# A change to a kernel

A Trainium2 kernel in raw Bass. Each change is traced through the code before it is run; then its result is given, and at the end why.

## The inputs

From the reference program:

~~~python
kernel_name = 'mk_xattn_seq_d1_seqx_r2_0a0028'
~~~

The reference program's inputs, by name, type and shape:

~~~text
x: float32 [16, 512, 512]
ctx_1024: float32 [16, 77, 512]
L0_xattn_Wq: float32 [512, 512]
L0_xattn_bq: float32 [512]
L0_xattn_Wk: float32 [512, 512]
L0_xattn_bk: float32 [512]
L0_xattn_Wv: float32 [512, 512]
L0_xattn_bv: float32 [512]
L0_xattn_Wo: float32 [512, 512]
L0_xattn_bo: float32 [512]
L0_xattn_ln_gamma: float32 [512]
L0_xattn_ln_beta: float32 [512]
~~~

## The kernel

This version passes the check below. Parts that the changes do not touch are left out, as marked.

~~~python
from contextlib import ExitStack
import concourse.bass as bass
from concourse import mybir
F32 = mybir.dt.float32
F32R = mybir.dt.float32r
ALU = mybir.AluOpType
ACT = mybir.ActivationFunctionType
AX_X = mybir.AxisListType.X
P = 128
D = 512
KC = D // P
DK = 32
HC = P // DK
NCH = D // P
HALF = 2 * HC
KP = 3 * DK
PAIR = 2 * NCH
EPS = 1e-5
# ... lines 19 to 21 left out
LAG_PV = 4
# ... lines 23 to 26 left out
LAG_STORE = 11
# ... lines 28 to 30 left out
class Slot:
    def __init__(self, u, k):
        self.u, self.k = u, k
    def back(self, lag):
        return Slot(self.u, self.k - lag)
    def over(self, d, plus=0, times=1):
        return self.u * (PAIR // d * times) + (self.k // d + plus) * times
    def valid(self, n):
        return not isinstance(self.u, int) or 0 <= PAIR * self.u + self.k < n
    def is_first(self):
        return isinstance(self.u, int) and PAIR * self.u + self.k == 0
def at_least(engine, sem, value):
    if not isinstance(value, int) or value > 0:
        engine.wait_ge(sem, value)
def all_at_least(engine, *waits):
    for _, value in waits:
        if not isinstance(value, int):
            engine.compute_val(value)
    for sem, value in waits:
        at_least(engine, sem, value)
def v_tiles(B, S2):
    return [(r, min(P, B * S2 - r)) for r in range(0, B * S2, P)]
def v_products(nc, keep, bank, parts, r, m):
    (cxh, cxl), wvh, wvl = parts, keep["wvh"], keep["wvl"]
    for kc in range(KC):
        for n, (x, w) in enumerate(((cxh, wvh), (cxh, wvl), (cxl, wvh))):
            last = nc.tensor.matmul(bank[0:m, :], x[:, kc, r:r + m], w[:, kc, :],
                                    start=(kc == 0 and n == 0), stop=(kc == KC - 1 and n == 2))
    return last
def project_context(nc, a, keep, kh_dram, kl_dram, v_dram, B, S2):
# ... lines 61 to 66 left out
    PK = 2 * NT
# ... lines 68 to 71 left out
    with ExitStack() as ctx:
        def sb(name, shape, dt):
            return ctx.enter_context(nc.sbuf_tensor(name, shape, dt))
        def sem(name):
            return ctx.enter_context(nc.semaphore(name))
        cx = sb("cx", [P, CX, NK], F32)
        cx1 = [sb(n, [P, KC, N1], F32R) for n in ("cx1h", "cx1l")]
        cx2 = keep["cx2"]
        w_raw = [sb(f"w_raw{i}", [P, KC, D], F32) for i in range(2)]
        wkh, wkl = sb("wkh", [P, KC, D], F32R), sb("wkl", [P, KC, D], F32R)
        kth, ktl = sb("kth", [P, 2, NK], F32R), sb("ktl", [P, 2, NK], F32R)
        bk_col = sb("bk_col", [P, KC], F32)
        pk = [ctx.enter_context(nc.psum_tensor(f"pk{i}", [P, D], F32)) for i in range(PK)]
        pv = [ctx.enter_context(nc.psum_tensor(f"pvv{i}", [P, D], F32)) for i in range(2)]
        wk_in, cx_in = ([sem(f"{n}_in{i}") for i in range(KC)] for n in ("wk", "cx"))
        biases_in, wv_in, wq_in = (sem(n) for n in ("biases_in", "wv_in", "wq_in"))
        kv_high, kv_low, q_high, q_low = (sem(n) for n in ("kv_high", "kv_low", "wq_high", "wq_low"))
        k_summed, k_high_out, k_low_out = sem("k_summed"), sem("k_high_out"), sem("k_low_out")
        k_stored = [sem(f"k_stored{i}") for i in range(2)]
        sel_ready = sem("sel_ready")
# ... lines 92 to 97 left out
        with nc.Block() as block:
            @block.sync
            def _(sp):
# ... lines 101 to 133 left out
                src = kh_dram.rearrange("(c j d) (b k) -> b j d c k", j=HC, d=DK, k=S2)[0]
                for j in range(HC):
                    sp.dma_start(keep["kb0"][DK * j:DK * (j + 1), :, S2 * j:S2 * (j + 1)].bitcast(F32),
                                 src[j]).then_inc(keep["kb_in"][0], 16)
                for i, (r, n) in enumerate(tiles_v):
# ... lines 139 to 141 left out
            def _(act):
                def high(part, signal):
                    raw, hi, _ = part
                    nc.scalar.copy(hi, raw).then_inc(signal, 1)
                def k_high(i):
# ... lines 147 to 150 left out
                    nc.scalar.activation(kth[:, c % 2, lo:hi], pk[i % PK][:, 0:hi - lo], ACT.Identity,
                                         bias=bk_col[:, c:c + 1]).then_inc(k_high_out, 1)
                def x_high(n):
                    act.wait_ge(xt_in[n % 2], 16 * (n // 2 + 1))
                    nc.scalar.copy(xh[:, 0, n, :], xt[:, n % 2, :]).then_inc(xh_ready, 1)
# ... lines 156 to 177 left out
            def _(dve):
                def low(i):
                    raw, hi, lo = first[i]
                    dve.wait_ge(kv_high, i + 1)
                    nc.vector.tensor_tensor(lo, raw, hi.bitcast(F32), ALU.subtract).then_inc(kv_low, 1)
                def k_low(i):
# ... lines 184 to 187 left out
                    nc.vector.scalar_tensor_tensor(
                        out=ktl[:, c % 2, lo:hi], in0=pk[i % PK][:, 0:hi - lo], scalar=bk_col[:, c:c + 1],
                        in1=kth[:, c % 2, lo:hi].bitcast(F32), op0=ALU.add, op1=ALU.subtract).then_inc(k_low_out, 1)
# ... lines 191 to 199 left out
                for i, (r, n) in enumerate(tiles_v):
# ... lines 201 to 203 left out
                    nc.vector.tensor_tensor(y[0:n, i % 4, :], pv[i % 2][0:n, :], bv_row[0:n, :],
                                            ALU.add).then_inc(v_out, 1)
            @block.gpsimd
            def _(pool):
# ... lines 208 to 215 left out
                def x_low(n):
                    pool.wait_ge(xh_ready, n + 1)
                    nc.gpsimd.tensor_tensor(xl[:, 0, n, :], xt[:, n % 2, :], xh[:, 0, n, :].bitcast(F32),
                                            ALU.subtract).then_inc(xl_ready, 1)
                x_low(0)
                x_low(1)
                for i, (raw, hi, lo) in enumerate(second):
                    pool.wait_ge(q_high, i + 1)
                    nc.gpsimd.tensor_tensor(lo, raw, hi.bitcast(F32), ALU.subtract).then_inc(q_low, 1)
# ... lines 225 to 227 left out
            def _(pe):
                def k_products(i, kc):
                    c, lo, hi = tiles_k[i]
                    (cxh, cxl), at = (cx1, lo) if hi <= N1 else (cx2, lo - N1)
                    for n, (w, x) in enumerate(((wkh, cxh), (wkh, cxl), (wkl, cxh))):
                        last = nc.tensor.matmul(pk[i % PK][:, 0:hi - lo], w[:, kc, P * c:P * (c + 1)],
                                                x[:, kc, at:at + hi - lo],
                                                start=(kc == 0 and n == 0), stop=(kc == KC - 1 and n == 2))
                    if kc == KC - 1:
                        last.then_inc(k_summed, 1)
# ... lines 238 to 247 left out
                for i, (r, m) in enumerate(tiles_v):
# ... lines 249 to 251 left out
def attend(nc, a, keep, kh_dram, kl_dram, v_dram, out, B, S, S2):
    NG = B * NCH
    QT = S // P
    NM = B * QT
    NS = NM - QT
    assert QT == NCH and B % 2 == 0
    SCALE = float(DK) ** -0.5
    QI = 3 * DK
    KR = QI + 1
    QB = S // DK
# ... lines 262 to 269 left out
    assert VT <= V_FIRST + len(V_SLOTS) and max(V_SLOTS) < LAG_PV
    xt_dram = a["x_t"].rearrange("b (c p) s -> (b c) p s", p=P)
    x_dram = a["x"].rearrange("b (t p) d -> (b t) p d", p=P)
    out_dram = out.rearrange("b (t p) d -> (b t) p d", p=P)
    with ExitStack() as ctx:
        def sb(name, shape, dt):
            return ctx.enter_context(nc.sbuf_tensor(name, shape, dt))
        def psum(name):
            return ctx.enter_context(nc.psum_tensor(name, [P, 512], F32))
        def sem(name):
            return ctx.enter_context(nc.semaphore(name))
        qh, ql = (sb(n, [P, 2, 2, S], F32R) for n in ("qh", "ql"))
        z = sb("z", [P, 2, HC, 2, S], F32R)
        ks = sb("ks", [P, 2, NCH * HC, S2], F32R)
        kb = [keep["kb0"], sb("kb1", [P, NCH, HC * S2], F32R)]
        vb = sb("vb", [P, 2, D], F32)
        nm, nmt = sb("nm", [P, QT, DK], F32), sb("nmt", [P, 2, QT, DK], F32)
        prob = sb("prob", [P, HC, S], F32)
        part = sb("part", [KP, HC * QB], F32)
        rec = sb("rec", [P, QB], F32)
        rden = sb("rden", [P, S], F32)
        cx = sb("cxt", [P, 2, S], F32)
        xn = sb("xn", [P, 2, D], F32)
        gamma, beta, bo = (sb(n, [P, D], F32) for n in ("gamma_row", "beta_row", "bo_row"))
# ... lines 294 to 300 stand in the diff
        xn_in = [sem(f"xn_in{i}") for i in range(2)]
        kb_in = keep["kb_in"]
        ks_in = [sem(f"ks_in{i}") for i in range(2)]
        vb_in = [sem(f"vb_in{i}") for i in range(2)]
        wo_in = [sem(f"wo_in{i}") for i in range(2)]
        z_in = [sem(f"z_in{i}") for i in range(2)]
        mx_in = [sem(f"mx_in{i}") for i in range(2)]
        stored = [sem(f"stored{i}") for i in range(4)]
        rows_in = sem("rows_in")
        x_last_in = [sem(f"x_last_in{t}") for t in range(QT)]
        q_summed, a_summed, s_summed, pv_summed, o_summed = (
            sem(n) for n in ("q_summed", "a_summed", "s_summed", "pv_summed", "o_summed"))
        wo_high, qh_ready, prob_ready, ch_ready, normed = (
            sem(n) for n in ("wo_high", "qh_ready", "prob_ready", "ch_ready", "normed"))
        max_turned, part_ready, rec_ready = (sem(n) for n in ("max_turned", "part_ready", "rec_ready"))
# ... lines 316 to 331 stand in the diff
            return y[:, m.k % 4, :]
        def last_batch_chunk(g, lag):
            if isinstance(g.u, int) and 0 <= PAIR * g.u + g.k - lag - (NG - NCH) < NCH:
                return PAIR * g.u + g.k - lag - (NG - NCH)
            return None
        def by_act(c):
            return isinstance(c.u, int) and 0 <= PAIR * c.u + c.k < 4
        def last_tile(n):
            if isinstance(n.u, int) and 0 <= PAIR * n.u + n.k - NG < QT:
                return PAIR * n.u + n.k - NG
            return None
        def v_in_slot(g):
            if not isinstance(g.u, int):
                return []
            return [V_FIRST + n for n, k in enumerate(V_SLOTS[:VT - V_FIRST]) if k == PAIR * g.u + g.k]
        def wo_in_slot(g):
            for half in range(2):
                if g.back(WO_SLOTS[half]).is_first():
# ... lines 350 to 356 stand in the diff
                    slot(Slot(u, k))
# ... lines 358 to 364 stand in the diff
        @block.sync
        def _(sp):
            def load_kb(b):
                i = b.k // NCH % 2
                all_at_least(sp, (a_summed, b.over(NCH, -1, NCH * QT)))
                src = kh_dram[b.over(NCH)]
                for j in range(HC):
                    sp.dma_start(kb[i][DK * j:DK * (j + 1), :, S2 * j:S2 * (j + 1)].bitcast(F32),
                                 src.rearrange("(c j d) k -> j d c k", j=HC, d=DK)[j]).then_inc(kb_in[i], 16)
            def load_ks(b):
                i = b.k // NCH % 2
                all_at_least(sp, (s_summed, b.over(NCH, -1, NCH * HC)))
                for part, src in enumerate((kh_dram, kl_dram, kh_dram)):
                    sp.dma_start(ks[DK * part:DK * (part + 1), i, :, :].bitcast(F32),
                                 src[b.over(NCH)].rearrange("(h d) k -> d h k", d=DK)).then_inc(ks_in[i], 16)
            def load_v(b):
                i = b.k // NCH % 2
                if isinstance(b.u, int) and b.u == 0:
                    tiles = range(-(-S2 // P) if b.is_first() else VT)
                    for j in range(min(4, len(tiles))):
                        sp.wait_ge(v_stored[j], 16 * len(tiles[j::4]))
# ... lines 386 to 390 left out
            for n in range(KC, -LAG_LOAD_X):
                load_xt(Slot(0, n))
            def load_wo(kc):
# ... lines 394 to 396 left out
                sp.dma_start(xn[:, kc % 2, :], a["Wo"][P * kc:P * (kc + 1), :]).then_inc(wo_in[kc % 2], 16)
            for kc in range(2):
                load_wo(kc)
            def load_maxima(c):
                i = c.k // 2 % 2
                all_at_least(sp, (max_turned, c.over(2, 1)))
                row = z[QI:KR, i, :, :, :].bitcast(F32).rearrange("o j c (t b r) -> o (j c) t b r", t=QT, r=DK)
                for b in range(P // DK):
                    sp.dma_start(row[:, :, :, b, :], nmt[DK * b:DK * b + HALF, i, :, :]).then_inc(mx_in[i], 16)
            def slot(g):
# ... lines 407 to 411 left out
                    load_v(g.back(2))
                if g.k % NCH == 1 and g.back(1 - NCH).valid(NG):
                    if g.back(1).is_first():
                        sp.wait_ge(kb1_zeroed, 1)
                    load_kb(g.back(1 - NCH))
                if g.back(LAG_STORE).valid(NS):
                    store(g.back(LAG_STORE))
                if g.k % 2 == 1 and g.back(1).valid(NG):
                    c = g.back(1)
                    i = c.k // 2 % 2
                    all_at_least(sp, (qh_ready, c.over(1, 2)), (ql_ready, c.over(1, 2)),
                                 (s_summed, c.over(2, -1, HALF)))
                    for part, src in enumerate((qh, qh, ql)):
                        for j in range(HC if part == 2 or not by_act(c) else 0):
                            sp.dma_start(z[DK * part:DK * (part + 1), i, j, :, :].bitcast(F32),
                                         src[DK * j:DK * (j + 1), i, :, :].bitcast(F32)).then_inc(z_in[i], 16)
                if g.back(WO_SLOTS[0] + 1).is_first():
                    load_wo(2)
                    load_wo(3)
            def store(m):
# ... lines 432 to 444 stand in the diff
        @block.tensor
        def _(pe):
            def project_q(g, kc):
                i, c = g.k // NCH % 2, g.k % NCH
                if kc == 0:
                    if c == 0:
                        pe.wait_ge(xh_ready, g.over(NCH, 1, KC))
                        pe.wait_ge(xl_ready, g.over(NCH, 1, KC))
                    at_least(pe, ql_ready, g.over(1))
                for n, (w, x) in enumerate(((wqh, xh), (wqh, xl), (wql, xh))):
                    last = nc.tensor.matmul(p_q[:], w[:, kc, P * c:P * (c + 1)], x[:, i, kc, :],
                                            start=(kc == 0 and n == 0), stop=(kc == KC - 1 and n == 2))
                if kc == KC - 1:
                    last.then_inc(q_summed, 1)
            def rowmax_scores(g, t):
                if t == 0:
                    pe.wait_ge(qh_ready, g.over(1, 1))
                    if g.k % NCH == 0:
                        pe.wait_ge(kb_in[g.k // NCH % 2], g.over(PAIR, 1, 16 * KB_DMAS))
                if t < 2:
                    at_least(pe, max_ready, g.over(1, -1, QT) + t + 3)
                else:
                    pe.wait_ge(max_ready, g.over(1, 0, QT) + t - 1)
                nc.tensor.matmul(p_a[t % 2][:, 0:HC * S2], qh[:, g.k // 2 % 2, g.k % 2, P * t:P * (t + 1)],
                                 kb[g.k // NCH % 2][:, g.k % NCH, :], start=True, stop=True).then_inc(a_summed, 1)
            def scores(g, j):
                i, h = g.k // 2 % 2, HC * (g.k % NCH) + j
                if j == 0:
# ... lines 473 to 476 left out
                    if g.k % NCH == 0:
                        pe.wait_ge(ks_in[g.k // NCH % 2], g.over(PAIR, 1, 16 * KS_DMAS))
                at_least(pe, prob_ready, g.over(1, 0, HC) + j - 1)
                nc.tensor.matmul(p_s[j % 2][0:S2, :], ks[0:KR, g.k // NCH % 2, h, :], z[0:KR, i, j, g.k % 2, :],
                                 start=True, stop=True).then_inc(s_summed, 1)
            def values(g):
                pe.wait_ge(prob_ready, g.over(1, 1, HC))
                if g.k % NCH == 0:
                    pe.wait_ge(vb_in[g.k // NCH % 2], g.over(PAIR, 1, 16))
# ... lines 486 to 488 left out
                for j in range(HC):
                    h = HC * (g.k % NCH) + j
                    nc.tensor.matmul(p_v[DK * j:DK * (j + 1), :], vb[0:S2, g.k // NCH % 2, DK * h:DK * (h + 1)],
                                     prob[0:S2, j, :], start=True, stop=True)
            def sums(g):
                pe.wait_ge(part_ready, g.over(1, 1))
                at_least(pe, rec_ready, g.over(1))
                for j in range(HC):
                    last = nc.tensor.matmul(p_den[DK * j:DK * (j + 1), 0:QB], sel[:], part[:, QB * j:QB * (j + 1)],
                                            start=True, stop=True)
                last.then_inc(pv_summed, 1)
            def project_out(m, kc):
                i, t = m.k // QT % 2, m.k % QT
                if kc == 0:
# ... lines 503 to 505 left out
                    if t == 0:
                        pe.wait_ge(ch_ready, m.over(QT, 1, KC))
                        pe.wait_ge(cl_ready, m.over(QT, 1, KC))
                    at_least(pe, y_ready, m.over(1))
                for n, (x, w) in enumerate(((ch, woh), (ch, wol), (cl, woh))):
                    last = nc.tensor.matmul(p_o[:], x[:, i, kc, P * t:P * (t + 1)], w[:, kc, :],
                                            start=(kc == 0 and n == 0), stop=(kc == KC - 1 and n == 2))
                if kc == KC - 1:
                    last.then_inc(o_summed, 1)
            def project_last(c):
                pe.wait_ge(ch_ready, NG - NCH + c + 1)
                pe.wait_ge(cl_ready, NG - NCH + c + 1)
                steps = [(t, c) for t in range(QT - 1)]
                if c >= NCH - 2:
                    steps += [(QT - 1, kc) for kc in (range(NCH - 1) if c == NCH - 2 else (c,))]
                for t, kc in steps:
                    bank, left, count = last_banks[t]
                    if kc == 0:
                        pe.wait_ge(left, count)
                    for n, (x, w) in enumerate(((ch, woh), (ch, wol), (cl, woh))):
                        last = nc.tensor.matmul(bank[:], x[:, (B - 1) % 2, kc, P * t:P * (t + 1)], w[:, kc, :],
                                                start=(kc == 0 and n == 0), stop=(kc == KC - 1 and n == 2))
                    if kc == KC - 1:
                        last.then_inc(o_summed, 1)
# ... lines 530 to 533 left out
            def slot(g):
                s, v, o = g.back(LAG_SCORE), g.back(LAG_PV), g.back(LAG_OUT)
# ... lines 536 to 549 left out
                for kc in range(KC):
                    if kc == 2 and not g.valid(NG):
                        sums(v)
                    if o.valid(NS):
# ... lines 554 to 562 left out
                c = last_batch_chunk(g, LAG_PV + 1)
                if c is not None:
                    project_last(c)
            run(pe, slot)
            project_last(NCH - 1)
        @block.scalar
        def _(act):
            def exp(g, j):
                act.wait_ge(s_summed, g.over(1, 0, HC) + j + 1)
# ... lines 572 to 576 left out
                nc.scalar.activation(prob[0:S2, j, :], p_s[j % 2][0:S2, :], ACT.Exp, scale=SCALE).then_inc(prob_ready, 1)
            def split_x_high(n):
# ... lines 579 to 582 left out
                nc.scalar.copy(xh[:, i, n.k % KC, :], xt[:, n.k % 2, :]).then_inc(xh_ready, 1)
            def q_high(g):
                i = g.k // 2 % 2
                act.wait_ge(q_summed, g.over(1, 1))
                at_least(act, a_summed, g.over(1, -3, QT))
                if g.k % 2 == 0:
                    at_least(act, z_in[i], g.over(4, 0, 16 * Z_DMAS))
                nc.scalar.activation(qh[:, i, g.k % 2, :], p_q[:], ACT.Identity,
                                     bias=bq_col[:, g.k % NCH:g.k % NCH + 1]).then_inc(qh_ready, 1)
            def ctx_high(g):
                i = g.k // NCH % 2
                act.wait_ge(cx_ready, g.over(1, 1))
                if g.is_first():
                    act.wait_ge(v_summed, VT)
                if g.k % NCH == 0:
                    at_least(act, o_summed, g.over(NCH, -1, QT))
                nc.scalar.copy(ch[:, i, g.k % NCH, :], cx[:, g.k % 2, :]).then_inc(ch_ready, 1)
            def square(m):
                i = m.k % 4
                act.wait_ge(y_ready, m.over(1, 1))
                nc.scalar.activation(xn[:, m.k % 2, :], y[:, i, :], ACT.Square, bias=ysum[:, i, :], scale=-float(D),
                                     accum_out=ssd[:, i, :]).then_inc(squared, 1)
            def load_residual(m):
# ... lines 606 to 608 left out
                all_at_least(act, (squared, m.over(1, -1)))
                act.dma_start(xn[:, m.k % 2, :], x_dram[m.over(1)]).then_inc(xn_in[m.k % 2], 16)
# ... lines 611 to 613 left out
            def load_last(t):
# ... lines 615 to 619 left out
                act.dma_start(x_last[t], x_dram[NS + t]).then_inc(x_last_in[t], 16)
            def normalize(m):
                i = m.k % 4
                act.wait_ge(nmr_ready, m.over(1, 1))
                nc.scalar.activation(rows(m), rows(m), ACT.Identity, bias=nmr[:, i, :],
                                     scale=rstd[:, i, :]).then_inc(normed, 1)
# ... lines 626 to 630 left out
            def split_wo_high(kc):
                act.wait_ge(wo_in[kc % 2], 16 * (kc // 2 + 1))
                act.wait_ge(v_summed, VT)
                nc.scalar.copy(keep["woh"][:, kc, :], xn[:, kc % 2, :]).then_inc(wo_high, 1)
            act.wait_ge(keep["bq_in"], 16)
            def slot(g):
                s, v, m, n = g.back(LAG_SCORE), g.back(LAG_PV), g.back(LAG_NORM), g.back(LAG_SPLIT)
# ... lines 638 to 642 left out
                if m.valid(NS):
                    square(m)
                if g.back(LAG_NORM - 2).valid(NS):
# ... lines 646 to 649 left out
                if g.k % 2 == 1 and by_act(g.back(1)):
                    i = g.k // 2 % 2
                    act.wait_ge(qh_ready, g.over(1, 1))
                    for part in range(2):
                        for j in range(HC):
                            act.dma_start(z[DK * part:DK * (part + 1), i, j, :, :].bitcast(F32),
                                          qh[DK * j:DK * (j + 1), i, :, :].bitcast(F32)).then_inc(z_in[i], 16)
                if v.valid(NG):
                    ctx_high(v)
                if g.back(LAG_NORMALIZE).valid(NS):
                    normalize(g.back(LAG_NORMALIZE))
                if g.is_first():
                    split_x_high(Slot(0, KC))
                if n.valid(NG):
                    split_x_high(n)
                if g.back(LAG_LOAD_X).valid(NG):
                    load_xt(g.back(LAG_LOAD_X))
                t = last_tile(g.back(LAG_LOAD_X))
                if t is not None and t < QT - 1:
                    load_last(t)
                if last_tile(g.back(-1)) == 0:
                    load_last(QT - 1)
                for kc in wo_in_slot(g):
                    split_wo_high(kc)
                for i in v_in_slot(g):
                    store_v(i)
# ... lines 676 to 686 stand in the diff
            dve.wait_ge(const_dve, 1)
            dve.wait_ge(keep["bq_in"], 16)
            def add_residual(m):
                i = m.k % 4
                dve.wait_ge(o_summed, m.over(1, 1))
                dve.wait_ge(xb_ready, m.over(1, 1))
                at_least(dve, stored[i], m.over(4, 0, 16))
                nc.vector.scalar_tensor_tensor(out=y[:, i, :], in0=p_o[:], scalar=0.0, in1=xn[:, m.k % 2, :],
                                               op0=ALU.add, op1=ALU.add,
                                               accum_out=ysum[:, i, :]).then_inc(y_ready, 1)
            def sum_keys(g):
                dve.wait_ge(prob_ready, g.over(1, 1, HC))
                at_least(dve, pv_summed, g.over(1))
                nc.vector.tensor_reduce(part[:], prob[0:KP, :, :].rearrange("p h (i r) -> p (h i) r", r=DK),
                                        AX_X, ALU.add, apply_transpose=True).then_inc(part_ready, 1)
            def invert_sums(g):
                dve.wait_ge(pv_summed, g.over(1, 1))
                at_least(dve, rden_ready, g.over(1))
                nc.vector.reciprocal(rec[:], p_den[:, 0:QB]).then_inc(rec_ready, 1)
                dve.wait_ge(rec_ready, g.over(1, 1))
# ... lines 707 to 717 stand in the diff
                nc.vector.tensor_scalar(ve[:, i, :], ssd[:, i, :], 1.0 / D ** 3, EPS, ALU.mult, ALU.add).then_inc(ve_ready, 1)
            def minus_mean_over_std(m):
                i = m.k % 4
                dve.wait_ge(rstd_ready, m.over(1, 1))
                nc.vector.tensor_scalar(nmr[:, i, :], ysum[:, i, :], rstd[:, i, :], -1.0 / D, ALU.mult,
                                        ALU.mult).then_inc(nmr_ready, 1)
            def divide(g):
                i = g.k % 2
                dve.wait_ge(rden_ready, g.over(1, 1))
# ... lines 727 to 737 stand in the diff
                if g.k % 2 == 0:
                    at_least(dve, z_in[i], g.over(4, 0, 16 * Z_DMAS))
                nc.vector.scalar_tensor_tensor(
                    out=ql[:, i, g.k % 2, :], in0=p_q[:], scalar=bq_col[:, g.k % NCH:g.k % NCH + 1],
                    in1=qh[:, i, g.k % 2, :].bitcast(F32), op0=ALU.add, op1=ALU.subtract).then_inc(ql_ready, 1)
            def row_maxima(g, t):
                dve.wait_ge(a_summed, g.over(1, 0, QT) + t + 1)
                if t == 0 and g.k % 2 == 0:
                    at_least(dve, max_turned, g.over(2))
                nc.vector.tensor_reduce(nm[:, t, g.k % 2:HALF:2],
                                        p_a[t % 2][:, 0:HC * S2].rearrange("p (h k) -> p h k", k=S2),
                                        AX_X, ALU.max, negate=True).then_inc(max_ready, 1)
            def add_bv(i):
                dve.wait_ge(v_summed, i + 1)
                dve.wait_ge(v_stored[i % 4], 16 * (i // 4))
                n = tiles_v[i][1]
                nc.vector.tensor_tensor(y[0:n, i % 4, :], p_vp[i % 2][0:n, :], bv_row[0:n, :],
                                        ALU.add).then_inc(v_out, 1)
            def turn_maxima(g):
                i = g.k // 2 % 2
                dve.wait_ge(max_ready, g.over(1, 1, QT))
                at_least(dve, mx_in[i], g.over(4, 0, 16 * MX_DMAS))
                nc.vector.transpose(nmt[:, i, :, :], nm[:]).then_inc(max_turned, 1)
            def slot(g):
                v, m = g.back(LAG_PV), g.back(LAG_NORM)
                if m.valid(NS) and not g.valid(NG):
                    add_residual(m)
                if v.valid(NG):
                    sum_keys(v)
                if g.back(LAG_NORMALIZE).valid(NS):
                    minus_mean_over_std(g.back(LAG_NORMALIZE))
                if m.valid(NS) and g.valid(NG):
                    add_residual(m)
                if g.valid(NG):
                    q_low(g)
                if v.valid(NG):
                    invert_sums(v)
                    divide(v)
                if m.valid(NS):
                    variance_of_squares(m)
                tiles = v_in_slot(g)
                if g.valid(NG):
                    for t in range(QT):
                        row_maxima(g, t)
                        if tiles and t == 1:
                            add_bv(tiles[0])
                    if g.k % 2 == 1:
# ... lines 785 to 822 stand in the diff
            pool.wait_ge(kb1_zeroed, 1)
            nc.gpsimd.memset(ks[QI:KR, :, :, :].bitcast(F32), 1.0).then_inc(const_pool, 1)
            pool.wait_ge(const_pool, 1)
            nc.gpsimd.memset(prob[DK * 2:KP, :, :], 0.0).then_inc(const_pool, 1)
            pool.wait_ge(const_pool, 2)
            def split_x_low(n):
                i = n.k // KC % 2
                pool.wait_ge(xh_ready, n.over(1, 1))
                nc.gpsimd.tensor_tensor(xl[:, i, n.k % KC, :], xt[:, n.k % 2, :],
                                        xh[:, i, n.k % KC, :].bitcast(F32), ALU.subtract).then_inc(xl_ready, 1)
            def inverse_std(m):
                i = m.k % 4
                pool.wait_ge(ve_ready, m.over(1, 1))
                nc.gpsimd.tensor_tensor(rstd[:, i, :], ve[:, i, :], minus_half[:], ALU.pow).then_inc(rstd_ready, 1)
            def scale(m):
                pool.wait_ge(normed, m.over(1, 1))
                nc.gpsimd.tensor_tensor(rows(m), rows(m), gamma[:], ALU.mult).then_inc(scaled, 1)
            def shift(m):
                pool.wait_ge(scaled, m.over(1, 1))
                nc.gpsimd.tensor_tensor(rows(m), rows(m), beta[:], ALU.add).then_inc(y_done, 1)
            def ctx_low(g):
                i = g.k // NCH % 2
                pool.wait_ge(ch_ready, g.over(1, 1))
                nc.gpsimd.tensor_tensor(cl[:, i, g.k % NCH, :], cx[:, g.k % 2, :],
                                        ch[:, i, g.k % NCH, :].bitcast(F32), ALU.subtract).then_inc(cl_ready, 1)
            def add_bo(m):
                if m.is_first():
                    pool.wait_ge(rows_in, 48)
                pool.wait_ge(xn_in[m.k % 2], m.over(2, 1, 16))
                nc.gpsimd.tensor_tensor(xn[:, m.k % 2, :], xn[:, m.k % 2, :], bo[:], ALU.add).then_inc(xb_ready, 1)
            def add_bo_last(t):
                pool.wait_ge(x_last_in[t], 16)
                nc.gpsimd.tensor_tensor(x_last[t], x_last[t], bo[:], ALU.add).then_inc(xb_last_ready, 1)
            def slot(g):
                v, m, n, b = g.back(LAG_PV), g.back(LAG_NORM), g.back(LAG_SPLIT), g.back(LAG_NORM - 1)
                if g.back(LAG_SCALE).valid(NS):
                    scale(g.back(LAG_SCALE))
                    shift(g.back(LAG_SCALE))
                if b.valid(NS):
                    add_bo(b)
                if v.valid(NG):
                    ctx_low(v)
                if m.valid(NS):
                    inverse_std(m)
                if g.is_first():
                    split_x_low(Slot(0, KC))
                if n.valid(NG):
                    split_x_low(n)
                t = last_tile(g.back(LAG_SPLIT + 1))
                if t is not None and t < QT - 1:
                    add_bo_last(t)
                if last_tile(g) == 0:
                    add_bo_last(QT - 1)
                for kc in wo_in_slot(g):
# ... lines 877 to 899 stand in the diff
    kh_dram = nc.dram_tensor("k_high", (D, B * S2), F32, kind="Internal").ap()
    kl_dram = nc.dram_tensor("k_low", (D, B * S2), F32, kind="Internal").ap()
    v_dram = nc.dram_tensor("v_all", (B, S2, D), F32, kind="Internal").ap()
    with ExitStack() as ctx:
        keep = {n: ctx.enter_context(nc.sbuf_tensor(n, [P, KC, D], F32R)) for n in ("wqh", "wql", "woh", "wol")}
        for n, shape, dt in (("bq_col", [P, KC], F32),
                             ("xt", [P, 2, S], F32),
                             ("xh", [P, 2, KC, S], F32R),
                             ("xl", [P, 2, KC, S], F32R),
                             ("y", [P, 4, D], F32),
                             ("kb0", [P, NCH, HC * S2], F32R),
                             ("bv_row", [P, D], F32),
                             ("sel", [KP, DK], F32), ("minus_half", [P, 1], F32)):
            keep[n] = ctx.enter_context(nc.sbuf_tensor(n, shape, dt))
        keep["wvh"], keep["wvl"] = keep["woh"], keep["wol"]
        n2, part = B * S2 - V_FIRST * P, 2 * KC * S
        assert n2 <= 2 * S
        for n in ("ch", "cl"):
            buffer = ctx.enter_context(nc.sbuf_tensor(n, [P, part], F32R))
            keep[n] = buffer[:].rearrange("p (b c s) -> p b c s", b=2, c=KC)
            keep.setdefault("cx2", []).append(buffer[:, 0:KC * n2].rearrange("p (c n) -> p c n", c=KC))
# ... lines 921 to 926 left out
def kernel(**inputs):
# ... lines 928 to 934 left out
    arrays = {"x": x, "x_t": np.ascontiguousarray(x.transpose(0, 2, 1)),
              "ctx_t": np.ascontiguousarray(context.reshape(-1, D).T)}
# ... lines 937 to 945 left out
~~~

## The check

Each version is built for the chip and then run in the instruction-level simulator with its race detector on. The run must end, and the outputs must be finite and agree with the reference within bounds. A version can fail by a data race, a semaphore race, a deadlock, NaN or inf, wrong values, a read of memory that it has not written, or a refusal by the build. The simulator fills memory that was never written with NaN and refuses most reads of bytes that still belong to an earlier tile.

## Change 1, to the kernel above

~~~diff
--- before.py
+++ after.py
@@ -294,7 +294,7 @@
         stats = sb("stats", [P, 4, 6], F32)
         mv = sb("mv", [P, 4, 2], F32)
         ve, rstd, nmr = (sb(n, [P, 4, 1], F32) for n in ("ve", "rstd", "nmr"))
-        ysum, ssd = (sb(n, [P, 4, 1], F32) for n in ("ysum", "ssd"))
+        ysum, ssd, nmean = (sb(n, [P, 4, 1], F32) for n in ("ysum", "ssd", "nmean"))
         p_q, p_v, p_den, p_o = (psum(n) for n in ("p_q", "p_v", "p_den", "p_o"))
         p_s = [psum(f"p_s{i}") for i in range(2)]
         p_a = [psum(f"p_a{i}") for i in range(2)]
@@ -316,16 +316,16 @@
         squared, const_pool = sem("squared"), sem("const_pool")
         ql_ready, max_ready, rden_ready, cx_ready, y_ready, stats_ready = (
             sem(n) for n in ("ql_ready", "max_ready", "rden_ready", "cx_ready", "y_ready", "stats_ready"))
-        mv_ready, ve_ready, nmr_ready, const_dve, y_last_scaled, y_last_done = (
-            sem(n) for n in ("mv_ready", "ve_ready", "nmr_ready", "const_dve", "y_last_scaled", "y_last_done"))
+        mv_ready, ve_ready, nmr_ready, const_dve, y_last_scaled, y_last_done, nmean_ready, rows_tail = (
+            sem(n) for n in ("mv_ready", "ve_ready", "nmr_ready", "const_dve", "y_last_scaled", "y_last_done", "nmean_ready", "rows_tail"))
         xb_ready, rstd_ready, scaled, y_done, cl_ready, kb1_zeroed, xb_last_ready, wo_low = (
             sem(n) for n in ("xb_ready", "rstd_ready", "scaled", "y_done", "cl_ready", "kb1_zeroed",
                              "xb_last_ready", "wo_low"))
         Z_DMAS, KB_DMAS, KS_DMAS, MX_DMAS = 3 * HC, HC, 3, P // DK
         last_banks = [(p_q, ql_ready, NG), (p_a[0], max_ready, NG * QT), (p_a[1], max_ready, NG * QT),
                       (p_s[0], prob_ready, NG * HC)]
+        gamma_tail, beta_tail = p_s[1], p_den
         x_last = [xt[:, 0, :], xt[:, 1, :], bv_row[:], vb[:, B % 2, :]]
-        ON_POOL = 2
         def rows(m):
             if isinstance(m.u, int) and PAIR * m.u + m.k >= NS:
                 return x_last[m.k % QT]
@@ -350,7 +350,7 @@
                     return [2 * half, 2 * half + 1]
             return []
         p_vp = [p_o, p_v]
-        def run(engine, slot):
+        def run(engine, slot, end=NG + LAG_PV):
             loop_from, loop_to = 2, NG // PAIR - 1
             for u in range(loop_from):
                 for k in range(PAIR):
@@ -358,7 +358,7 @@
             with engine.Fori(loop_from, loop_to) as u:
                 for k in range(PAIR):
                     slot(Slot(u, k))
-            for k in range(PAIR * loop_to, NG + LAG_PV):
+            for k in range(PAIR * loop_to, end):
                 slot(Slot(k // PAIR, k % PAIR))
         kh_dram, kl_dram = (k.rearrange("d (b k) -> b d k", k=S2) for k in (kh_dram, kl_dram))
         block = ctx.enter_context(nc.Block())
@@ -432,13 +432,14 @@
                 all_at_least(sp, (y_done, m.over(1, 1)))
                 sp.dma_start(out_dram[m.over(1)], y[:, m.k % 4, :]).then_inc(stored[m.k % 4], 16)
             run(sp, slot)
-            for m in range(NG + LAG_PV - LAG_STORE, NS):
-                store(Slot(0, m))
-            for t in (0, 2, 1, 3):
-                if t < ON_POOL:
-                    sp.wait_ge(y_done, NS + t + 1)
-                else:
-                    sp.wait_ge(y_last_done, t - ON_POOL + 1)
+            store(Slot(0, NS - 3))
+            for m in (NS - 2, NS - 1):
+                sp.wait_ge(y_last_done, m - NS + 3)
+                sp.dma_start(out_dram[m], y[:, m % 4, :]).then_inc(stored[m % 4], 16)
+            sp.wait_ge(y_done, NS - 1)
+            sp.dma_start(out_dram[NS], x_last[0]).then_inc(stored[0], 16)
+            for n, t in enumerate((2, 3, 1)):
+                sp.wait_ge(y_last_done, n + 3)
                 sp.dma_start(out_dram[NS + t], x_last[t]).then_inc(stored[t], 16)
             for i in range(4):
                 sp.wait_ge(stored[i], 16 * (NM // 4))
@@ -676,11 +677,26 @@
                 if g.back(WO_SLOTS[0]).is_first():
                     for row, src in ((gamma, "ln_gamma"), (beta, "ln_beta"), (bo, "bo")):
                         act.dma_start(row[:], a[src].partition_broadcast(P)).then_inc(rows_in, 16)
-            run(act, slot)
-            normalize(Slot(0, NS - 2))
+            run(act, slot, NG + LAG_PV - 1)
+            def square_last(t):
+                act.wait_ge(y_ready, NS + t + 1)
+                act.wait_ge(ve_ready, NS - 4 + t + 1)
+                nc.scalar.activation(xn[:, t % 2, :], x_last[t], ACT.Square, bias=ysum[:, t, :], scale=-float(D),
+                                     accum_out=ssd[:, t, :]).then_inc(squared, 1)
+            act.wait_ge(prob_ready, NG * HC)
+            nc.scalar.copy(gamma_tail[:], gamma[:]).then_inc(rows_tail, 1)
+            square(Slot(0, NS - 2))
+            normalize(Slot(0, NS - 3))
+            act.wait_ge(rec_ready, NG)
+            nc.scalar.copy(beta_tail[:], beta[:]).then_inc(rows_tail, 1)
+            ctx_high(Slot(0, NG - 1))
             square(Slot(0, NS - 1))
-            for m in range(NS - 1, NS + ON_POOL):
-                normalize(Slot(0, m))
+            square_last(0)
+            square_last(1)
+            square_last(2)
+            normalize(Slot(0, NS))
+            square_last(3)
+            normalize(Slot(0, NS + 1))
         @block.vector
         def _(dve):
             nc.vector.memset(nm[:], 0.0).then_inc(const_dve, 1)
@@ -707,11 +723,6 @@
                 at_least(dve, cx_ready, g.over(1))
                 nc.vector.transpose(rden[:].rearrange("p (i r) -> p i r", r=DK),
                                     rec[:].unsqueeze(2).broadcast_to([P, QB, DK])).then_inc(rden_ready, 1)
-            def variance(m):
-                i = m.k % 4
-                nc.vector.bn_aggr(mv[:, i, :], stats[:, i, :]).then_inc(mv_ready, 1)
-                dve.wait_ge(mv_ready, m.k - NS + 1)
-                nc.vector.tensor_scalar(ve[:, i, :], mv[:, i, 1:2], EPS, None, ALU.add).then_inc(ve_ready, 1)
             def variance_of_squares(m):
                 i = m.k % 4
                 dve.wait_ge(squared, m.over(1, 1))
@@ -727,11 +738,6 @@
                 at_least(dve, ch_ready, g.over(1, -1))
                 at_least(dve, cl_ready, g.over(1, -1))
                 nc.vector.tensor_tensor(cx[:, i, :], p_v[:], rden[:], ALU.mult).then_inc(cx_ready, 1)
-            def mean_over_std(m):
-                i = m.k % 4
-                dve.wait_ge(rstd_ready, m.over(1, 1))
-                nc.vector.scalar_tensor_tensor(out=nmr[:, i, :], in0=mv[:, i, 0:1], scalar=-1.0, in1=rstd[:, i, :],
-                                               op0=ALU.mult, op1=ALU.mult).then_inc(nmr_ready, 1)
             def q_low(g):
                 i = g.k // 2 % 2
                 dve.wait_ge(qh_ready, g.over(1, 1))
@@ -785,38 +791,60 @@
                         turn_maxima(g)
                 if tiles:
                     add_bv(tiles[1])
-            run(dve, slot)
+            run(dve, slot, NG + LAG_PV - 1)
             def add_last(t):
                 dve.wait_ge(o_summed, NS + t + 1)
                 dve.wait_ge(xb_last_ready, t + 1)
-                nc.vector.tensor_tensor(x_last[t], last_banks[t][0][:], x_last[t], ALU.add).then_inc(y_ready, 1)
-                dve.wait_ge(y_ready, NS + t + 1)
-                nc.vector.bn_stats(stats[:, t, :], x_last[t]).then_inc(stats_ready, 1)
-                dve.wait_ge(stats_ready, t + 1)
-                variance(Slot(0, NS + t))
-            def center_scale(t):
-                nc.vector.scalar_tensor_tensor(out=x_last[t], in0=x_last[t], scalar=mv[:, t, 0:1], in1=gamma[:],
-                                               op0=ALU.subtract, op1=ALU.mult).then_inc(y_last_scaled, 1)
-            def divide_shift(t):
-                dve.wait_ge(rstd_ready, NS + t + 1)
-                dve.wait_ge(y_last_scaled, t - ON_POOL + 1)
-                nc.vector.scalar_tensor_tensor(out=x_last[t], in0=x_last[t], scalar=rstd[:, t, :], in1=beta[:],
-                                               op0=ALU.mult, op1=ALU.add).then_inc(y_last_done, 1)
-            m = Slot(0, NS - 1)
-            minus_mean_over_std(Slot(0, NS - 2))
-            add_residual(m)
-            variance_of_squares(m)
+                dve.wait_ge(squared, NS - 4 + t + 1)
+                nc.vector.scalar_tensor_tensor(out=x_last[t], in0=last_banks[t][0][:], scalar=0.0, in1=x_last[t],
+                                               op0=ALU.add, op1=ALU.add, accum_out=ysum[:, t, :]).then_inc(y_ready, 1)
+            def minus_mean(m, n):
+                dve.wait_ge(y_ready, m + 1)
+                nc.vector.tensor_scalar(nmean[:, m % 4, :], ysum[:, m % 4, :], -1.0 / D, None,
+                                        ALU.mult).then_inc(nmean_ready, 1)
+                dve.wait_ge(nmean_ready, n + 1)
+            def center_scale(m, n):
+                minus_mean(m, n)
+                dve.wait_ge(squared, m + 1)
+                dve.wait_ge(rows_tail, 1)
+                nc.vector.scalar_tensor_tensor(out=rows(Slot(0, m)), in0=rows(Slot(0, m)), scalar=nmean[:, m % 4, :],
+                                               in1=gamma_tail[:], op0=ALU.add, op1=ALU.mult).then_inc(y_last_scaled, 1)
+            def divide_shift(m, n):
+                dve.wait_ge(rstd_ready, m + 1)
+                dve.wait_ge(y_last_scaled, n + 1)
+                dve.wait_ge(rows_tail, 2)
+                nc.vector.scalar_tensor_tensor(out=rows(Slot(0, m)), in0=rows(Slot(0, m)), scalar=rstd[:, m % 4, :],
+                                               in1=beta_tail[:], op0=ALU.mult, op1=ALU.add).then_inc(y_last_done, 1)
+            def shift_last(t):
+                dve.wait_ge(scaled, NS)
+                nc.vector.tensor_tensor(x_last[t], x_last[t], beta_tail[:], ALU.add).then_inc(y_last_done, 1)
+            add_residual(Slot(0, NS - 2))
+            sum_keys(Slot(0, NG - 1))
+            minus_mean_over_std(Slot(0, NS - 3))
+            invert_sums(Slot(0, NG - 1))
+            divide(Slot(0, NG - 1))
+            variance_of_squares(Slot(0, NS - 2))
+            add_residual(Slot(0, NS - 1))
+            center_scale(NS - 2, 0)
+            variance_of_squares(Slot(0, NS - 1))
+            center_scale(NS - 1, 1)
+            divide_shift(NS - 2, 0)
             add_last(0)
-            minus_mean_over_std(m)
+            divide_shift(NS - 1, 1)
             add_last(1)
-            mean_over_std(Slot(0, NS))
+            variance_of_squares(Slot(0, NS))
             add_last(2)
-            mean_over_std(Slot(0, NS + 1))
-            center_scale(2)
+            variance_of_squares(Slot(0, NS + 1))
+            minus_mean_over_std(Slot(0, NS))
             add_last(3)
-            divide_shift(2)
-            center_scale(3)
-            divide_shift(3)
+            variance_of_squares(Slot(0, NS + 2))
+            minus_mean_over_std(Slot(0, NS + 1))
+            center_scale(NS + 2, 2)
+            variance_of_squares(Slot(0, NS + 3))
+            center_scale(NS + 3, 3)
+            divide_shift(NS + 2, 2)
+            divide_shift(NS + 3, 3)
+            shift_last(1)
         @block.gpsimd
         def _(pool):
             nc.gpsimd.memset(kb[1][:].bitcast(F32), 0.0).then_inc(kb1_zeroed, 1)
@@ -877,23 +905,32 @@
                     pool.wait_ge(wo_high, kc + 1)
                     nc.gpsimd.tensor_tensor(keep["wol"][:, kc, :], xn[:, kc % 2, :],
                                             keep["woh"][:, kc, :].bitcast(F32), ALU.subtract).then_inc(wo_low, 1)
-            run(pool, slot)
-            last = {t: Slot(0, NS + t) for t in range(-3, QT)}
-            scale(last[-3])
-            shift(last[-3])
-            inverse_std(last[-1])
-            scale(last[-2])
-            shift(last[-2])
-            inverse_std(last[0])
-            scale(last[-1])
-            inverse_std(last[1])
-            shift(last[-1])
-            inverse_std(last[2])
-            scale(last[0])
-            inverse_std(last[3])
-            shift(last[0])
-            scale(last[1])
-            shift(last[1])
+            run(pool, slot, NG + LAG_PV - 1)
+            def scale_last(t):
+                pool.wait_ge(normed, NS - 2 + t + 1)
+                nc.gpsimd.tensor_tensor(x_last[t], x_last[t], gamma[:], ALU.mult).then_inc(scaled, 1)
+            def inverse_std_last(t):
+                if t < 2:
+                    pool.wait_ge(normed, NS - 4 + t + 1)
+                else:
+                    pool.wait_ge(y_last_done, t - 1)
+                inverse_std(Slot(0, NS + t))
+            add_bo(Slot(0, NS - 1))
+            scale(Slot(0, NS - 4))
+            shift(Slot(0, NS - 4))
+            scale(Slot(0, NS - 3))
+            inverse_std(Slot(0, NS - 2))
+            ctx_low(Slot(0, NG - 1))
+            inverse_std(Slot(0, NS - 1))
+            shift(Slot(0, NS - 3))
+            inverse_std_last(0)
+            inverse_std_last(1)
+            scale_last(0)
+            inverse_std_last(2)
+            pool.wait_ge(scaled, NS - 1)
+            nc.gpsimd.tensor_tensor(x_last[0], x_last[0], beta[:], ALU.add).then_inc(y_done, 1)
+            inverse_std_last(3)
+            scale_last(1)
 def xattn(nc, a, out):
     B, S, _ = a["x"].shape
     S2 = a["ctx_t"].shape[1] // B
~~~

### Trace

1. The diff, in order.
 - SBUF gains `nmean` [P,4,1].
 - Semaphores gain `nmean_ready` and `rows_tail`. `gamma_tail`/`beta_tail` alias banks `p_s[1]`/`p_den`. `ON_POOL` goes.
 - `run` takes `end`.
 - Sync: the tail stores wait on other counts of `y_done` and `y_last_done`.
 - Scalar: `run` ends one slot early. The tail copies gamma and beta to PSUM, adds `square_last`, and normalizes only NS-3, NS and NS+1.
 - Vector: the bn_stats path (`variance`, `mean_over_std`) goes. `add_last`, `center_scale` and `divide_shift` are rewritten, and the tail gets a new order.
 - Pool: `run` ends one slot early, with a new tail.

2. Which work did the dropped slot g=NG+3 hold? With NS=NG-4, the old vector tail began with `minus_mean_over_std(Slot(0, NS - 2))` and `add_residual` of NS-1. So the slot held residual NS-2 (lag 9) and normalization NS-3 (lag 10). The old pool tail began at scale NS-3, so the slot held NS-4 (lag 11). The new tails spell out `square(NS-2)`, `normalize(NS-3)`, `ctx_high(NG-1)`, `add_residual(NS-2)`, `sum_keys`, `invert_sums`, `divide`, `add_bo(NS-1)`, `scale(NS-4)`, `shift(NS-4)`, `inverse_std(NS-2)` and `ctx_low`. Nothing is lost. `Slot(0, k)` gives the same `over` values and parities as the split slot.

3. Are the borrowed banks free? The gamma copy follows `act.wait_ge(prob_ready, NG * HC)`, when every exp has read `p_s[1]`; `project_last` uses only `p_q`, `p_a[0]`, `p_a[1]` and `p_s[0]`. The beta copy follows `act.wait_ge(rec_ready, NG)`, the last read of `p_den`, itself after the last `sums`. Vector reads wait on `rows_tail` 1 or 2. Writes are fp32, 512 columns, one bank. Each new vector instruction has one PSUM tensor input, within the limit the Trainium skill's PSUM page gives. The banks close cleanly.

4. Is gamma or beta read by ScalarE before its DMA lands? `rows_in` 48 is awaited by pool in the first `add_bo`; then `xb_ready` leads to `add_residual`, then to `y_ready`, which ScalarE awaits in `square`. That chain orders it.

5. Statistics buffers in the tail. `square_last(t)` overwrites `ssd[t]`, last read by variance NS-4+t; `act.wait_ge(ve_ready, NS - 4 + t + 1)` covers that. `xn[0]` was written by square NS-2, and `y_ready` NS+1 comes after the vector wait on `squared` NS-1. `add_last(2)` follows variance NS, so `square_last(0)` is complete too. `ysum[t]` is rewritten after `squared` NS-4+t+1. `rstd[0]`/`rstd[1]` are rewritten after `normed` NS-3 and NS-2, and `rstd[2]`/`rstd[3]` after `y_last_done` 1 and 2, the divides of NS-2 and NS-1. No race appears here.

6. `nmean_ready`: calls n=0,1,2,3 make 1,2,3,4, and each is awaited as n+1. `y_last_scaled` has the same four. `y_last_done`: NS-2 gives 1, NS-1 gives 2, tile 2 gives 3, tile 3 gives 4, tile 1 gives 5. Sync waits 1, 2, then 3, 4, 5 for t=2,3,1. The values match the rows stored.

7. `y_done`: shifts 0..NS-3 give NS-2, which `store(NS-3)` needs; tile 0's beta add gives NS-1, which sync awaits. `scaled`: NS-2 after scale NS-3, then NS-1 and NS, as pool and `shift_last` wait.

8. Arithmetic: `nmean` is -sum/D, then (x + nmean)·gamma, then ·rstd + beta. Square forms (sum - D·x)², summing to D³·var, and variance divides by `D ** 3`. The values would be right.

9. `normed` counts: `normalize` runs for 0..NS-3 (count NS-2), then NS (NS-1), then NS+1 (NS). `scale_last` waits for NS-1 and NS, an index shifted by two because tiles NS-2 and NS-1 no longer go through `normalize`.

10. Is `nmr_ready` shifted likewise? Its only printed producer left is `minus_mean_over_std`, one increment per call. Calls: 0..NS-4 in the slots, NS-3 in the tail, giving NS-2. NS-2 and NS-1 use `center_scale` and `divide_shift`, which increment `nmean_ready`, `y_last_scaled` and `y_last_done`, never `nmr_ready`. Then `minus_mean_over_std(Slot(0, NS))` gives NS-1, and the call with NS+1 gives NS. The final value is NS.

11. The consumer is unchanged: `act.wait_ge(nmr_ready, m.over(1, 1))`. For `normalize(Slot(0, NS))`, `over(1, 1)` is 0·8 + (NS+1) = NS+1. With B=4 as an example, NG=16 and NS=12: calls for 0..9 make 10, then 12 and 13 make 12, while the wait asks for 13. `normalize(Slot(0, NS + 1))` would ask for 14. The old tail called the producers for NS-2, NS-1, NS and NS+1, reaching NS+2, so the old waits were met.

12. Could an unseen line supply the missing two? The printed vector slot calls the function once per valid m, under `g.back(LAG_NORMALIZE).valid(NS)`, and step 2 fixes the last slot call. The removed `mean_over_std` was the only other producer. The count stays at NS.

13. What stands behind it: ScalarE issues `square_last(3)` and then sits at `normalize(NS)`. Vector can still finish tile 2. Pool's `scale_last(0)` waits for `normed` NS-1, which stays at NS-2; sync waits for `y_done` NS-1. Tiles 0 and 1 of the last batch are never stored, and the run cannot end.

14. Earlier parts of the tail have no cycle: vector's `add_residual(NS-1)` needs the PE's full `run`, and the beta copy needs only `invert_sums`, which precedes it. The traced buffers show no race ahead of the stall. The fault holds on every schedule, since it is a count that is never reached. The forecast is a hang at `normalize(Slot(0, NS))`, waiting for `nmr_ready` NS+1 against a maximum of NS.

Verdict before the run: it deadlocks (chance of passing: 4 in 100).

### Result

The version deadlocked.

~~~text
DeadlockException: Deadlock detected!
simulate(): machine quiescent with 9 timeline(s) still parked — deadlock:
  The program has branches, so an instruction said to be still to come may never run.
  Core 0: ACT is stuck at I-4303 (Activation, kernel.py:625): nmr_ready (Sem179) is 60 and must be >= 61. Everything found on this core that adds to it has run; DVE I-5534 (TensorScalarPtr, kernel.py:733) is the last in program order.
  Core 0: DVE is stuck at I-5542 (TensorScalarPtr, kernel.py:729): squared (Sem169) is 63 and must be >= 64. ACT I-4306 (Activation, kernel.py:684) would add 1, but comes 2 instructions after I-4303, where ACT is stuck.
  Core 0: PL is stuck at I-5988 (TensorTensor, kernel.py:911): normed (Sem165) is 58 and must be >= 59. ACT I-4303 (Activation, kernel.py:625) would add 1, but ACT is stuck at it; 1 more instruction would add to it.
  Core 0: PE is stuck at I-6007 (EventSemaphore, just after kernel.py:527): barrier_Pool_Activation_PE_DVE_SP_release (Sem97) is 0 and must be >= 1. PL I-6014 (EventSemaphore) would add 4, but comes 10 instructions after I-5988, where PL is stuck.
  Core 0: SP is stuck at I-1107 (DMACopy, kernel.py:440): y_done (Sem188) is 58 and must be >= 59. PL I-5993 (TensorTensor, kernel.py:931) would add 1, but comes 3 instructions after I-5988, where PL is stuck.
~~~

## Trying a fix

Steps 10 and 11 found this fault. ACT's line has `nmr_ready` at 60, needing 61: NS and NS+1 with NS = 60. The DVE, PL and SP lines follow from ACT. Lowering only the two tail waits by two, as `scale_last` does, mends both `normalize` calls.

~~~diff
--- before.py
+++ after.py
@@ -684,4 +684,8 @@
                 nc.scalar.activation(xn[:, t % 2, :], x_last[t], ACT.Square, bias=ysum[:, t, :], scale=-float(D),
                                      accum_out=ssd[:, t, :]).then_inc(squared, 1)
+            def normalize_last(t):
+                act.wait_ge(nmr_ready, NS - 2 + t + 1)
+                nc.scalar.activation(x_last[t], x_last[t], ACT.Identity, bias=nmr[:, t, :],
+                                     scale=rstd[:, t, :]).then_inc(normed, 1)
             act.wait_ge(prob_ready, NG * HC)
             nc.scalar.copy(gamma_tail[:], gamma[:]).then_inc(rows_tail, 1)
@@ -695,7 +699,7 @@
             square_last(1)
             square_last(2)
-            normalize(Slot(0, NS))
+            normalize_last(0)
             square_last(3)
-            normalize(Slot(0, NS + 1))
+            normalize_last(1)
         @block.vector
         def _(dve):
~~~

The waits become NS-1 and NS, the counts left by `minus_mean_over_std` for NS and NS+1. Each also follows the variance that awaited the tile's `square_last`, so the in-place write is ordered. `normed` then reaches NS-1 and NS, which releases `scale_last`, and `square_last(3)` releases the vector engine. No buffer or semaphore is added. The remaining risk is a race or wrong value in the tail that the stall hid; the recounted buffers show none. Chance of passing: 90 in 100.

The patched version passed the check.

The pass confirms that waits of 59 and 60 can be met and that no second fault stood behind the stall for this check; the patched version was not run on a chip. The patch cures the fault. Each read of `nmr` stays ordered after its write, and no overlap or part of the change is given up. `normalize` could instead take the wanted count as an argument. Both waits were changed together, so neither was tested alone.

## Why change 1 failed

A wait for a count can pass only if the semaphore reaches that count, and its value must be at least the one that announces the data read next. Here `minus_mean_over_std` adds one per call, whatever the tile's index.

Before the change every index up to NS+1 had one producer call, through `minus_mean_over_std` or `mean_over_std`, so tile index plus one was also the count.

A chip would hang too: the Trainium skill's page on debugging hangs names unsatisfiable semaphore waits as a cause. No chip run was made.

The trace in hindsight. Steps 10 and 11 decided it, and step 12 holds. Step 9's `normed` NS-2 is the message's 58.

Step 13 is false twice. "ScalarE issues `square_last(3)` and then sits at `normalize(NS)`": the code puts `normalize(Slot(0, NS))` before `square_last(3)`. "Vector can still finish tile 2": `variance_of_squares(Slot(0, NS + 3))` needs `squared` 64, has 63, and stands before `divide_shift(NS + 2, 2)`. None of the last four tiles is stored. Step 3 also overstates one point: the new `tensor_scalar` in `minus_mean` has no PSUM input at all, which keeps it within the limit.

Step 2 inferred unprinted lags from the old tail; the printed counts agree. The patched version keeps the bank reuse and buffer orders of steps 3 to 5, so those doubts are settled for the check.

To carry over. When a change moves some tiles to another path, recount every semaphore whose wait value is computed from the tile index: count the remaining producer calls up to each later wait, and compare with the number that the unchanged consumer asks for.
